# A change to a kernel

A Trainium2 kernel in raw Bass. Each change is traced through the code before it is run; then its result is given, and at the end why.

## The inputs

From the reference program:

~~~python
kernel_name = 'mk_gps_d1_gnn_r8_3a47c1'
~~~

The reference program's inputs, by name, type and shape:

~~~text
x: float32 [6250, 256]
src: int32 [200000]
dst: int32 [200000]
L0_gnn_W: float32 [256, 256]
L0_gnn_att_src: float32 [8, 32]
L0_gnn_att_dst: float32 [8, 32]
L0_gnn_bias: float32 [256]
L0_gnn_gamma: float32 [256]
L0_gnn_beta: float32 [256]
L0_mix_Wq: float32 [4, 256, 256]
L0_mix_Wk: float32 [4, 256, 256]
L0_mix_Wv: float32 [4, 256, 256]
L0_mix_Wo: float32 [4, 256, 256]
L0_mix_bo: float32 [4, 256]
L0_mix_ln1_g: float32 [4, 256]
L0_mix_ln1_b: float32 [4, 256]
L0_mix_W1: float32 [4, 256, 1024]
L0_mix_b1: float32 [4, 1024]
L0_mix_W2: float32 [4, 1024, 256]
L0_mix_b2: float32 [4, 256]
L0_mix_ln2_g: float32 [4, 256]
L0_mix_ln2_b: float32 [4, 256]
L0_ffn_gate_w: float32 [256, 8]
L0_ffn_gate_b: float32 [8]
L0_ffn_w1: float32 [8, 256, 1024]
L0_ffn_b1: float32 [8, 1024]
L0_ffn_w2: float32 [8, 1024, 256]
L0_ffn_b2: float32 [8, 256]
~~~

## The kernel

This version passes the check below. Parts that the changes do not touch are left out, as marked.

~~~python
import math
from contextlib import ExitStack
import concourse.bass as bass
from concourse import mybir
F32 = mybir.dt.float32
BF16 = mybir.dt.bfloat16
I32 = mybir.dt.int32
U32 = mybir.dt.uint32
U16 = mybir.dt.uint16
F32R = mybir.dt.float32r
ALU = mybir.AluOpType
ACT = mybir.ActivationFunctionType
AX = mybir.AxisListType
P = 125
D = 256
KC = D // 128
HEADS = 8
DH = D // HEADS
# ... lines 19 to 25 left out
class Kit:
# ... lines 27 to 40 left out
    def sb(self, name, shape, dt=F32):
        return self.ctx.enter_context(self.nc.sbuf_tensor(f"{self.stage}_{name}", shape, dt))
# ... lines 43 to 53 left out
    def ps(self, name, shape, dt=F32):
        return self.ctx.enter_context(self.nc.psum_tensor(f"{self.stage}_{name}", shape, dt))
    def sem(self, name):
        self.sems.append(self.nc.alloc_semaphore(f"{self.stage}_{name}"))
# ... lines 58 to 61 left out
def seen(count):
    return count + 1
# ... lines 64 to 90 left out
def aggregate_stats(dve, chain, mean, var, stats, size):
    even, odd, dev_even, dev_odd = stats[:, :, 1], stats[:, :, 4], stats[:, :, 2], stats[:, :, 5]
    chain.step(dve.tensor_tensor(mean, even, odd, ALU.add))
    chain.step(dve.tensor_tensor(var, even, odd, ALU.subtract))
# ... lines 95 to 103 left out
def split_rest(dve, rest, whole, high):
    return dve.tensor_tensor(rest.bitcast(F32R), whole, high, ALU.subtract)
# ... lines 106 to 108 left out
        last = pe.matmul(out, lhs[a].bitcast(F32R), rhs[b].bitcast(F32R), start=start and i == 0, stop=stop and i == len(order) - 1)
    return last
HALVES = (slice(0, 112), slice(112, P))
# ... lines 112 to 114 left out
def row(vec, parts):
    return vec.rearrange("(a n) -> a n", a=1).broadcast_to([parts, vec.shape[0]])
def prepare(nc, io, dram, keep, NT):
# ... lines 118 to 123 left out
    with ExitStack() as ctx:
        k = Kit(nc, ctx, "prep")
        X, stats, ie = keep["X"], keep["stats"], keep["ie"]
# ... lines 127 to 129 left out
        rstd, shift = k.sb("rstd", [P, NT]), k.sb("shift", [P, NT])
# ... lines 131 to 136 left out
        ps_t = [k.ps(f"ps_t{b}", [128, 4, 128])[:, 0:KC, 0:P] for b in range(RT)]
        ps_h = [k.ps(f"ps_h{b}", [P, 512]) for b in range(RH)]
# ... lines 139 to 143 left out
        before = k.sb("before", [P, 1], I32)
# ... lines 145 to 216 left out
        def _(pool):
# ... lines 218 to 227 left out
            for g, (a, b) in enumerate(PARTS):
                pool.wait_ge(xn_ready, seen(b))
                pool.tensor_tensor(x[:, a:b, :], x[:, a:b, :], X[:, a:b, :], ALU.add).then_inc(sum_ready, 1)
        @block.vector
        def _(dve):
            chain = Chain(dve, dve_done)
            dve.wait_ge(w_loaded, seen(48))
            chain.step(dve.tensor_tensor(w_att[:, :, 0, :], w[:, :, 0:D], att[:, 0:1, :].broadcast_to([128, KC, D]), ALU.mult))
            chain.link(dve.tensor_tensor(w_att[:, :, 1, :], w[:, :, 0:D], att[:, 1:2, :].broadcast_to([128, KC, D]), ALU.mult))
            for kc in range(KC):
                dve.tensor_reduce(w[:, kc, D:W2], w_att[:, kc].rearrange("p a (h e) -> p (a h) e", e=DH), AX.X, ALU.add).then_inc(w_ready, 1)
            for g, (a, b) in enumerate(PARTS):
                part = slice(a, b)
# ... lines 241 to 246 left out
                dve.scalar_tensor_tensor(out=shift[:, part], in0=mean[:, part], scalar=-1.0, in1=rstd[:, part],
# ... lines 248 to 258 left out
            chain.link(dve.tensor_scalar(junk, dst_short[:], first_f[:], 0.0, ALU.is_equal, ALU.add, accum_out=length[:]))
# ... lines 260 to 268 left out
            def count_chunks(t):
                chain.link(dve.tensor_scalar(junk[:, 0:NC], starts[:], keep["node"][:, t:t + 1], 0.0, ALU.is_lt, ALU.add, accum_out=count1[:, t:t + 1]))
            def count_xn(t):
                dve.wait_ge(xn_ready, seen(t + 1))
                dve.bn_stats(stats[:, t, :], X[:, t, :]).then_inc(xn_counted, 1)
# ... lines 274 to 293 left out
        def _(pe):
            pe.wait_ge(ident_ready, seen(1))
            def transposes(t):
# ... lines 297 to 299 left out
                for kc in range(KC):
                    last = pe.transpose(ps_t[t % RT][:, kc, :], X[:, t, kc * 128:(kc + 1) * 128], keep["ident"][0:P, 0:P])
# ... lines 302 to 317 left out
        def _(act):
# ... lines 319 to 321 left out
            def normalise(t):
# ... lines 323 to 325 left out
                act.activation(X[:, t, :], x[:, t, :], ACT.Identity, bias=shift[:, t:t + 1], scale=rstd[:, t:t + 1]).then_inc(xn_ready, 1)
# ... lines 327 to 334 left out
            for s in range(NT + 4):
                if s < NT:
                    normalise(s)
# ... lines 338 to 347 left out
def written_out(layer, n_groups, steps, at_start, at_end, turns=0):
    depth = max((lag for lag, _ in steps), default=0)
    for k in range(max(n_groups + depth, turns)):
        at_start(k)
        for lag, f in steps:
            if 0 <= k - lag < n_groups:
                f(Group(k - lag, 0, k - lag, layer, n_groups))
        at_end(k)
# ... lines 356 to 371 left out
def mix(nc, io, dram, keep, NT):
    N = io["x"].shape[0]
    L, _, FF = io["L0_mix_W1"].shape
    NG = NT // 2
    T2 = 2 * P
    FC = FF // 128
    SCALE = float(DH) ** -0.25
    uses = (NG // 2 + NG % 2, NG // 2)
    E_LOCAL = dram["src"].shape[1]
    with ExitStack() as ctx:
        k = Kit(nc, ctx, "mix")
        X, stats, ie = keep["X"], keep["stats"], keep["ie"]
        (big, hL), (w1, w2, uT) = k.share(
            [("big", [128, NT, D]), ("hL", [128, 2, KC, T2])],
            [("w1", [128, KC, FF]), ("w2", [128, FC, D]), ("uT", [128, 2, FC, T2])])
        kT_all = big[:].rearrange("p t d -> p (t d)")[:, 0:KC * N].rearrange("p (k n) -> p k n", k=KC)
        extra = big[0:P]
        wq, wk, wv, wo = (k.sb(n, [128, KC, D]) for n in ("wq", "wk", "wv", "wo"))
        ln = k.sb("ln", [128, 4, KC])
        bo = big[:].rearrange("p t d -> p (t d)")[:, KC * N:KC * N + D][:, None, :]
        b2 = k.sb("b2", [P, 1, D])
        b1 = k.sb("b1", [128, FC])
        mean, var = k.sb("mean", [P, NT, 1]), k.sb("var", [P, NT])
        rstd = k.sb("rstd", [P, NT, 1])
        rtmp = k.sb("rtmp", [P, 2, NT])
        shifts = k.sb("shifts", [P, NT])
        xhat = k.sb("xhat", [P, 2, 2, D])
        hT = k.sb("hT", [128, 2, KC, T2])
        kexp = k.sb("kexp", [128, 2, KC, T2])
        kt = k.sb("kt", [P, 2, 2, D])
        vt = k.sb("vt", [P, 2, 2, D])
        kmaxs, ksums = k.sb("kmaxs", [128, KC, NG]), k.sb("ksums", [128, KC, NG])
        kmax, kbias = k.sb("kmax", [128, KC]), k.sb("kbias", [128, KC])
        ksum, krec = k.sb("ksum", [128, KC]), k.sb("krec", [128, KC])
        out_ready = k.sem("out_ready")
        passed_sp = k.sem("passed_sp")
        same_head = k.sb("same_head", [128, 4, DH])
# ... lines 409 to 416 stand in the diff
        def tok(bank):
            return bank[0:P, :].rearrange("p (t d) -> p t d", t=2)
        def feat(bank):
            return bank[:, 0:KC * T2].rearrange("p (k n) -> p k n", k=KC)
        pair = lambda name: [k.sem(f"{name}{b}") for b in range(2)]
        x_loaded = k.sem("x_loaded")
# ... lines 423 to 429 stand in the diff
        kbias_ready = k.sem("kbias_ready")
# ... lines 431 to 437 stand in the diff
        down_in_psum, down_taken = pair("down_in_psum"), pair("down_taken")
        bias_added = k.sem("bias_added")
        wf_loaded = k.sem("wf_loaded")
        mix_stored = k.sem("mix_stored")
        E = E_LOCAL * P
        NSTEP = E_LOCAL // STEP
        RING = 3
        got = k.sb("got", [P, RING, STEP, RW])
        got_rows = got[:].rearrange("p b c w -> p (b c w)")[:, 0:NT * CH // 2].bitcast(U16).rearrange("p (t e) -> p t e", e=CH)
        spare = got[:].rearrange("p b c w -> p (b c w)")[:, NT * CH // 2:]
        count2, r1, scat_f, scat_i = (spare[:, i * NT:(i + 1) * NT] for i in range(4))
        scat_i = scat_i.bitcast(U32)
        r0 = spare[:, 4 * NT:5 * NT + 1]
        ad0 = k.sb("ad0", [P, HEADS])
        ad_in, same_in = k.sb("ad_in", [P, 2, STEP, HEADS]), k.sb("same_in", [P, 2, STEP])
        W1 = HEADS * (STEP + 1)
        same_h, ad_h, upto, logit, top, gap = (k.sb(n, [P, HEADS, STEP + 1]) for n in ("same_h", "ad_h", "upto", "logit", "top", "gap"))
        ad_run = upto
        apart = k.sb("apart", [P, W1 + 1])
        kept = k.sb("kept", [P, HEADS])
        carried = k.sb("carried", [P, D + HEADS])
        junk2 = carried[:, 0:CH]
        flat = lambda tile: tile[:].rearrange("p h c -> p (h c)")
        rows_gathered = k.gather_sem("rows_gathered")
        shifted, scattered, ad0_loaded = k.gather_sem("shifted"), k.gather_sem("scattered"), k.gather_sem("ad0_loaded")
        r0_ready, scat_ready, ad_ready = k.sem("r0_ready"), k.sem("scat_ready"), k.sem("ad_ready")
        gathered = [k.gather_sem(f"gathered{b}") for b in range(RING)]
        got_stored = [k.sem(f"got_stored{b}") for b in range(RING)]
        ad_loaded = [k.sem(f"ad_loaded{b}") for b in range(2)]
        edge_done, gap_ready, p_ready, carry_taken, rows_done = (k.sem(n) for n in ("edge_done", "gap_ready", "p_ready", "carry_taken", "rows_done"))
        PHASES = ("keys", "values", "queries", "feed")
        TURNS = {"keys": NG, "values": NG, "queries": NG + 2, "feed": NG + 3}
        AHEAD = {"keys": 2, "values": 0, "queries": 0, "feed": 1}
        SHARES = {"keys": 4, "values": 5, "queries": 3, "feed": 15}
# ... lines 472 to 483 left out
        def _(sp):
            def load_first(l):
# ... lines 486 to 490 left out
                sp.dma_start(bo[:], io["L0_mix_bo"][ds(l, 1)][None].broadcast_to([128, 1, D])).then_inc(wa_loaded, 16)
            def load_feed(l):
# ... lines 493 to 495 left out
                sp.dma_start(b2[:], io["L0_mix_b2"][ds(l, 1)][None].broadcast_to([P, 1, D])).then_inc(wb_loaded, 16)
                sp.dma_start(b1[:], io["L0_mix_b1"][ds(l, 1)].rearrange("l (k p) -> p (l k)", p=128),
                             allow_slow_non_contiguous=True).then_inc(wb_loaded, 16)
            def layer(l):
                wait_apart(sp, res2_done, seen(l * (NG * 2)), passed_sp)
# ... lines 501 to 504 left out
                pipeline(sp, l, NG, [(0, store_h)])
                for b in range(2):
                    wait_apart(sp, h_stored[b], seen((l + 1) * (16 * uses[b])), passed_sp)
                def load_h(g):
                    wait_apart(sp, v_in_psum[g.b], seen(g.m), passed_sp)
                    wait_apart(sp, q_in_psum[g.b], seen(l * uses[g.b]), passed_sp)
                    sp.dma_start(hL[:, g.b], dram["hT"][ds(g.i, 1)].rearrange("g p k n -> p (g k) n")).then_inc(h_loaded[g.b], 16)
                pipeline(sp, l, NG, [(0, load_h)])
                def load_h2(g):
                    wait_apart(sp, q_in_psum[g.b], seen(g.m), passed_sp)
                    wait_apart(sp, v_in_psum[g.b], seen((l + 1) * uses[g.b]), passed_sp)
                    sp.dma_start(hL[:, g.b], dram["hT"][ds(g.i, 1)].rearrange("g p k n -> p (g k) n")).then_inc(h_loaded2[g.b], 16)
                pipeline(sp, l, NG, [(0, load_h2)])
            load_first(0)
            with sp.Fori(0, L - 1, 1) as l:
                layer(l)
                for b in range(2):
                    wait_apart(sp, q_in_psum[b], seen((l + 1) * uses[b]), passed_sp)
# ... lines 523 to 531 left out
            in_halves(sp, dram["mix_out"].rearrange("(t p) d -> p t d", p=P), X, mix_stored)
            sp.wait_ge(mix_stored, seen(32))
        @block.gpsimd
        def _(pool):
            pool.memset(same_head[:], 1.0).then_inc(const_ready, 1)
            pool.wait_ge(const_ready, seen(1))
            pool.affine_select(out=same_head[:], in_=same_head[:], compare_op=ALU.is_ge, fill=0.0,
                               base=0, pattern=[[-DH, 4], [0, DH]], channel_multiplier=1).then_inc(const_ready, 1)
            pool.wait_ge(const_ready, seen(2))
            pool.affine_select(out=same_head[:], in_=same_head[:], compare_op=ALU.is_ge, fill=0.0,
                               base=DH - 1, pattern=[[DH, 4], [0, DH]], channel_multiplier=-1).then_inc(const_ready, 1)
# ... lines 543 to 569 left out
        def layer_norm_stats(dve, chain, g):
            for t in range(2):
                chain.step(dve.bn_stats(stats[:, ds(2 * g.i + t, 1), :], X[:, ds(2 * g.i + t, 1), :]))
        @block.vector
        def _(dve):
            chain = Chain(dve, dve_done)
            edge = Chain(dve, edge_done)
            def edge_start():
# ... lines 578 to 582 left out
                for t in range(NT):
                    edge.link(dve.tensor_scalar(junk2, got_rows[:, t, :], keep["node"][:, t:t + 1], 0.0, ALU.is_lt, ALU.add, accum_out=count2[:, t:t + 1]))
# ... lines 585 to 591 left out
                edge.link(dve.tensor_copy(keep["last"][:], scat_f[:]))
# ... lines 593 to 597 left out
            def wide(row):
                return row[:, :, None].broadcast_to([P, HEADS, DH])
            def edge_logits(s):
                b = s % 2
                dve.wait_ge(ad_loaded[b], seen(32 * (s // 2 + 1)))
                edge.step(dve.tensor_copy(same_h[:, :, 1:], same_in[:, b, None, :].broadcast_to([P, HEADS, STEP])))
# ... lines 604 to 614 left out
                dve.tensor_tensor(gap[:], logit[:], top[:], ALU.subtract).then_inc(gap_ready, 1)
                dve.wait_ge(gap_ready, seen(s + 1))
                edge.link(dve.tensor_copy(logit[:, :, 0:1], top[:, :, STEP:]))
            def edge_weigh(s, c):
# ... lines 619 to 622 left out
                edge.link(dve.tensor_tensor(part[:, :, 0:D].rearrange("p c (h e) -> p c h e", e=DH), part[:, :, 0:D].rearrange("p c (h e) -> p c h e", e=DH),
                                            part[:, :, D:D + HEADS, None].broadcast_to([P, 2, HEADS, DH]), ALU.mult))
            def edge_carry(s):
# ... lines 626 to 629 left out
                edge.step(dve.tensor_tensor(carried[:, 0:D].rearrange("p (h e) -> p h e", e=DH), last[:, 0:D].rearrange("p (h e) -> p h e", e=DH), wide(kept[:]), ALU.mult))
# ... lines 631 to 661 left out
            for l in range(L):
                chain.at(l * per_layer)
                dve.wait_ge(res2_done, seen(l * (2 * NG)))
                aggregate_stats(dve, chain, mean[:, :, 0], var[:], stats, D)
                rsqrt_eps(dve, chain, rstd[:, :, 0], var[:], (rtmp[:, 0, :], rtmp[:, 1, :]))
                for b in range(2):
                    dve.wait_ge(x1T_in_psum[b], seen(l * uses[b]))
                give_shift()
                def key_max(g):
                    dve.wait_ge(k_copied[g.b], seen(g.m + 1))
                    dve.tensor_reduce(kmaxs[:, :, ds(g.i, 1)], kT_all[:, :, ds(g.i * T2, T2)], AX.X, ALU.max).then_inc(kmax_taken[g.b], 1)
                written_out(l, NG, [(0, key_max)], *edges(l, "keys"))
                for b in range(2):
                    dve.wait_ge(kmax_taken[b], seen((l + 1) * uses[b]))
                chain.link(dve.tensor_reduce(kmax[:], kmaxs[:], AX.X, ALU.max))
                dve.tensor_scalar(kbias[:], kmax[:], -SCALE, None, ALU.mult).then_inc(kbias_ready, 1)
                if l == 0:
                    edge_start()
                written_out(l, NG, [], *edges(l, "values"))
                for b in range(2):
                    dve.wait_ge(ctx_done[b], seen((l + 1) * uses[b]))
                for kc in range(KC):
                    last = dve.tensor_tensor(ctxT[:, kc, :], ps[4][:, kc * 128:(kc + 1) * 128],
                                             same_head[:].rearrange("p a b -> p (a b)"), ALU.mult)
                last.then_inc(ctx_ready, 1)
                chain.link(dve.tensor_reduce(ksum[:], ksums[:], AX.X, ALU.add))
                chain.link(dve.reciprocal(krec[:], ksum[:]))
                dve.wait_ge(wm_in_psum, seen(l + 1))
                for kc in range(KC):
                    chain.step(dve.tensor_scalar(wm[:, kc, :], ps[5][:, kc * D:(kc + 1) * D], krec[:, kc:kc + 1], None, ALU.mult))
                dve.wait_ge(wa_loaded, seen((l + 1) * (16 * 7)))
                chain.link(dve.tensor_scalar(bo[:], bo[:], 1.0 / HEADS, None, ALU.mult))
                dve.tensor_tensor(wm[:], wm[:], bo[:].broadcast_to([128, KC, D]), ALU.add).then_inc(wm_ready, 1)
                def per_head(ap):
                    return ap.rearrange("p t (h e) -> p (t h) e", e=DH)
# ... lines 697 to 716 stand in the diff
                        c = Chain(dve, sem)
                        c.at(0)
                        rows = X[:, ds(2 * g.i, 2), :]
                        dve.wait_ge(ready[g.b], seen(g.m + 1))
                        dve.tensor_tensor(rows, tok(ps[banks + g.b]), rows, ALU.add).then_inc(taken[g.b], 1)
                        if bias is None:
                            dve.wait_ge(taken[g.b], seen(g.m + 1))
                        else:
                            dve.wait_ge(taken[g.b], seen(g.m + 1))
                            dve.tensor_tensor(rows, rows, bias[:].broadcast_to([P, 2, D]), ALU.add).then_inc(bias_added, 1)
# ... lines 727 to 733 stand in the diff
                rsqrt_eps(dve, chain, rstd[:, :, 0], var[:], (rtmp[:, 0, :], rtmp[:, 1, :]))
                for b in range(2):
                    dve.wait_ge(xT_in_psum[b], seen((l + 1) * uses[b]))
                give_shift()
                dve.wait_ge(wb_loaded, seen((l + 1) * (16 * 4)))
                written_out(l, NG, [(3, residual(6, down_in_psum, down_taken, b2, res2_done))], *edges(l, "feed"))
            dve.wait_ge(x_loaded, seen(32))
            dve.wait_ge(res2_done, seen(L * NG * 2))
            dve.tensor_tensor(X[:], X[:], extra, ALU.add).then_inc(out_ready, 1)
        @block.tensor
        def _(pe):
            ident = keep["ident"]
            pe.wait_ge(const_ready, seen(3))
            with pe.Fori(0, L, 1) as l:
                def all_of(sems, layers):
                    for b in range(2):
                        pe.wait_ge(sems[b], seen(layers * uses[b]))
                def to_features(bank, src):
                    for kc in range(KC):
                        for t in range(2):
                            last = pe.transpose(feat(bank)[:, kc, t * P:(t + 1) * P], src[:, t, kc * 128:(kc + 1) * 128], ident[0:P, 0:P])
                    return last
                def by_node(bank, lhs, w):
                    for t in range(2):
                        for kc in range(KC):
                            last = pe.matmul(tok(bank)[:, t, :], lhs[:, kc, t * P:(t + 1) * P], w[:, kc, :], start=(kc == 0), stop=(kc == KC - 1))
                    return last
                all_of(h2T_ready, l)
                for f in range(FC // 2):
                    pe.wait_ge(gelu_done[f], seen(l * NG))
                pe.wait_ge(wa_loaded, seen((l + 1) * (16 * 7)))
                def x_transposes(g):
                    pe.wait_ge(xhat_ready[g.b], seen(g.m + 1))
                    pe.wait_ge(hT_ready[g.b], seen(g.m))
                    to_features(ps[g.b], xhat[:, g.b]).then_inc(xT_in_psum[g.b], 1)
                def keys(g):
                    pe.wait_ge(hT_ready[g.b], seen(g.m + 1))
                    pe.wait_ge(k_copied[g.b], seen(g.m))
                    for dc in range(KC):
                        for kc in range(KC):
                            last = pe.matmul(feat(ps[2 + g.b])[:, dc, :], wk[:, kc, dc * 128:(dc + 1) * 128], hT[:, g.b, kc, :],
                                             start=(kc == 0), stop=(kc == KC - 1))
                    last.then_inc(k_in_psum[g.b], 1)
                pipeline(pe, l, NG, [(0, x_transposes), (1, keys)])
                all_of(hT_ready, l + 1)
                all_of(k_copied, l + 1)
                for q in range(2 * KC):
                    pe.matmul(ps[4][:, q * 64:(q + 1) * 64], ident[0:64, :], ident[0:64, 64:128], start=(q == 0), stop=False, skip_group_check=True)
                def kv(g):
                    pe.wait_ge(kexp_ready[g.b], seen(g.m + 1))
                    pe.wait_ge(k_ready[g.b], seen(g.m))
                    for t in range(2):
                        for kc in range(KC):
                            last = pe.transpose(tok(ps[g.b])[:, t, kc * 128:(kc + 1) * 128], kexp[:, g.b, kc, t * P:(t + 1) * P], ident[:])
                    last.then_inc(kx_in_psum[g.b], 1)
                    pe.wait_ge(h_loaded[g.b], seen((g.m + 1) * 16))
                    pe.wait_ge(v_ready[g.b], seen(g.m))
                    by_node(ps[2 + g.b], hL[:, g.b], wv).then_inc(v_in_psum[g.b], 1)
                def context(g):
                    pe.wait_ge(k_ready[g.b], seen(g.m + 1))
                    pe.wait_ge(v_ready[g.b], seen(g.m + 1))
                    for t in range(2):
                        for kc in range(KC):
                            half = slice(kc * 128, (kc + 1) * 128)
                            last = pe.matmul(ps[4][:, half], vt[:, g.b, t, half], kt[:, g.b, t, half], start=False, stop=False, skip_group_check=True)
                    last.then_inc(ctx_done[g.b], 1)
                pipeline(pe, l, NG, [(0, kv), (1, context)])
                pe.wait_ge(ctx_ready, seen(l + 1))
                for kc in range(KC):
                    last = pe.matmul(ps[5][:, kc * D:(kc + 1) * D], ctxT[:, kc, :], wo[:, kc, :], start=True, stop=True)
                last.then_inc(wm_in_psum, 1)
                all_of(k_ready, l + 1)
                all_of(v_ready, l + 1)
                all_of(down_taken, l)
                def q_transposes(g):
                    pe.wait_ge(q_ready[g.b], seen(g.m + 1))
                    pe.wait_ge(qT_ready[g.b], seen(g.m))
# ... lines 811 to 817 stand in the diff
                    pe.wait_ge(attn_taken[g.b], seen(g.m))
# ... lines 819 to 825 stand in the diff
                def x1_transposes(g):
                    pe.wait_ge(xhat2_ready[g.b], seen(g.m + 1))
                    pe.wait_ge(h2T_ready[g.b], seen(g.m))
                    to_features(ps[g.b], xhat[:, g.b]).then_inc(x1T_in_psum[g.b], 1)
                def down(g):
                    pe.wait_ge(down_taken[g.b], seen(g.m))
                    n = pe.snap(l * NG + g.i)
                    for f in range(FC // 2):
                        pe.wait_ge(gelu_done[f], seen(n + 1))
                    for t in range(2):
                        for f in range(FC):
                            last = pe.matmul(tok(ps[6 + g.b])[:, t, :], uT[:, g.b, f, t * P:(t + 1) * P], w2[:, f, :], start=(f == 0), stop=(f == FC - 1))
                    last.then_inc(down_in_psum[g.b], 1)
                def up(g):
                    pe.wait_ge(h2T_ready[g.b], seen(g.m + 1))
                    n = pe.snap(l * NG + g.i)
                    for f in range(FC):
                        if f % 2 == 0:
                            pe.wait_ge(gelu_done[f // 2], seen(n))
                        for kc in range(KC):
                            last = pe.matmul(feat(ps[2 + f // 2])[:, f % 2, :], w1[:, kc, f * 128:(f + 1) * 128], hT[:, g.b, kc, :], start=(kc == 0), stop=(kc == KC - 1))
                        if f % 2:
                            last.then_inc(up_in_psum[f // 2], 1)
                pe.wait_ge(wf_loaded, seen((l + 1) * 32))
                pipeline(pe, l, NG, [(0, x1_transposes), (1, up), (2, down)])
        @block.scalar
        def _(act):
            def edge_inputs(s):
                b = s % 2
                act.dma_start(ad_in[:, b], dram["ad_edge"].rearrange("(p c) h -> p c h", p=P)[:, s * STEP:(s + 1) * STEP, :]).then_inc(ad_loaded[b], 16)
                act.dma_start(same_in[:, b], dram["same"].rearrange("(p c) -> p c", p=P)[:, s * STEP:(s + 1) * STEP]).then_inc(ad_loaded[b], 16)
            edge_out = dram["edge_out"].rearrange("(p c) w -> p c w", p=P)
            def edge_store(s):
                act.wait_ge(rows_done, seen(s + 1))
                in_halves(act, edge_out[:, s * STEP:(s + 1) * STEP, :], got[:, s % RING], got_stored[s % RING])
            def edge_exp(s):
                b = s % RING
                act.wait_ge(gap_ready, seen(s + 1))
                act.activation(kept[:], gap[:, :, 0], ACT.Exp)
                act.activation(got[:, b, :, D + HEADS:RW].rearrange("p c h -> p h c"), top[:, :, 1:], ACT.Copy)
                act.activation(got[:, b, :, D:D + HEADS].rearrange("p c h -> p h c"), gap[:, :, 1:], ACT.Exp).then_inc(p_ready, 1)
# ... lines 867 to 877 left out
            for l in range(L):
                def all_of(sems, layers):
                    for b in range(2):
                        act.wait_ge(sems[b], seen(layers * uses[b]))
                act.wait_ge(wa_loaded, seen((l + 1) * (16 * 7)))
                for f in range(FC // 2):
                    act.wait_ge(up_in_psum[f], seen(l * NG))
                all_of(down_in_psum, l)
                def norm(ready, done):
                    def f(g):
                        act.wait_ge(done[g.b], seen(g.m))
                        for t in range(2):
                            last = act.activation(xhat[:, g.b, t:t + 1, :], X[:, ds(2 * g.i + t, 1), :], ACT.Identity,
                                                  bias=shifts[:, ds(2 * g.i + t, 1)], scale=rstd[:, ds(2 * g.i + t, 1), 0])
# ... lines 892 to 894 left out
                def take_hT(which, in_psum, done, ready):
                    def f(g):
                        act.wait_ge(in_psum[g.b], seen(g.m + 1))
                        done(g)
                        for kc in range(KC):
                            last = act.activation(hT[:, g.b, kc, :], feat(ps[g.b])[:, kc, :], ACT.Identity,
                                                  bias=ln[:, which + 1, kc:kc + 1], scale=ln[:, which, kc:kc + 1])
                        last.then_inc(ready[g.b], 1)
                    return f
                def hT_stored(g):
                    act.wait_ge(k_in_psum[g.b], seen(g.m))
                    act.wait_ge(h_stored[g.b], seen(g.m * 16))
                def copy_k(g):
                    act.wait_ge(k_in_psum[g.b], seen(g.m + 1))
                    act.activation(kT_all[:, :, ds(g.i * T2, T2)], feat(ps[2 + g.b]), ACT.Copy).then_inc(k_copied[g.b], 1)
                written_out(l, NG, [(0, norm(xhat_ready, xT_in_psum)), (1, take_hT(0, xT_in_psum, hT_stored, hT_ready)), (2, copy_k)], *exps(l, "keys"))
                all_of(attn_in_psum, l)
                all_of(qT_in_psum, l)
                all_of(k_copied, l + 1)
                act.wait_ge(kbias_ready, seen(l + 1))
                def exp_k(g):
                    act.wait_ge(kx_in_psum[g.b], seen(g.m))
                    for kc in range(KC):
                        last = act.activation(kexp[:, g.b, kc, None, :], kT_all[:, kc:kc + 1, ds(g.i * T2, T2)], ACT.Exp, bias=kbias[:, kc:kc + 1], scale=SCALE,
                                              accum_out=ksums[:, kc, ds(g.i, 1)])
                    last.then_inc(kexp_ready[g.b], 1)
                def take_v(g):
                    act.wait_ge(v_in_psum[g.b], seen(g.m + 1))
                    act.wait_ge(ctx_done[g.b], seen(g.m))
                    act.activation(vt[:, g.b], tok(ps[2 + g.b]), ACT.Copy).then_inc(v_ready[g.b], 1)
                def take_k(g):
                    act.wait_ge(kx_in_psum[g.b], seen(g.m + 1))
                    act.wait_ge(ctx_done[g.b], seen(g.m))
                    act.activation(kt[:, g.b], tok(ps[g.b]), ACT.Copy).then_inc(k_ready[g.b], 1)
                for b in range(2):
                    act.wait_ge(q_exped[b], seen(l * uses[b]))
                written_out(l, NG, [(0, exp_k), (1, take_k), (1, take_v)], *exps(l, "values"))
                all_of(ctx_done, l + 1)
                all_of(kx_in_psum, l + 1)
                def take_qT(g):
                    act.wait_ge(qT_in_psum[g.b], seen(g.m + 1))
# ... lines 936 to 944 stand in the diff
                if l == 0:
                    act.wait_ge(ad_ready, seen(1))
                    edge_inputs(0)
                written_out(l, NG, [(2, take_qT), (0, exp_q)], *exps(l, "queries"))
                all_of(k_in_psum, l + 1)
                for b in range(2):
                    act.wait_ge(h_stored[b], seen((l + 1) * (16 * uses[b])))
                act.wait_ge(wb_loaded, seen((l + 1) * (16 * 4)))
                all_of(down_in_psum, l)
                def h2T_used(g):
                    if g.i >= 2:
                        act.wait_ge(up_in_psum[FC // 2 - 1], seen(l * NG + g.i - 1))
                def gelu(g):
                    n = l * NG + g.i
                    act.wait_ge(down_in_psum[g.b], seen(g.m))
                    for f in range(FC // 2):
                        act.wait_ge(up_in_psum[f], seen(n + 1))
                        for h in range(2):
                            last = act.activation(uT[:, g.b, 2 * f + h, :], feat(ps[2 + f])[:, h, :], ACT.Gelu, bias=b1[:, 2 * f + h:2 * f + h + 1])
                        last.then_inc(gelu_done[f], 1)
                act.wait_ge(shift_ready, seen(2 * l + 2))
                written_out(l, NG, [(0, norm(xhat2_ready, x1T_in_psum)), (1, take_hT(2, x1T_in_psum, h2T_used, h2T_ready)), (2, gelu)], *exps(l, "feed"))
            edge_store(NSTEP - 1)
            for b in range(RING):
                act.wait_ge(got_stored[b], seen(32 * len(range(b, NSTEP, RING))))
def settle(nc, io, dram, keep, NT):
    E = io["src"].shape[0]
    EL = E // P
    PIECES = 5
    PT = NT // PIECES
    with ExitStack() as ctx:
        k = Kit(nc, ctx, "set")
        acc, own = keep["acc"], keep["self"]
        rows = k.sb("rows", [P, NT, RW])
# ... lines 979 to 994 left out
        scale = k.sb("scale", [P, 2, HEADS])
# ... lines 996 to 999 left out
        ps_s = [k.ps(f"ps_s{i}", [128, 512]) for i in range(KC)]
        ps_f = [k.ps(f"ps_f{i}", [128, 512]) for i in range(KC)]
        ps_m, ps_d = k.ps("ps_m", [P, 512]), k.ps("ps_d", [P, 512])
        ps_c = k.ps("ps_c", [P, 512])
# ... lines 1004 to 1010 left out
        def by_head(ap):
            return ap.rearrange("p t (h e) -> p t h e", e=DH)
        @block.sync
        def _(sp):
            sp.dma_start(ends[:], out.rearrange("(p c) w -> p c w", p=P)[:, EL - 1, :]).then_inc(n["ends_loaded"], 16)
            for tile, c in ((firsts, 0), (lasts, EL - 1)):
                sp.dma_start(tile[:], io["dst"].rearrange("(a p c) -> a p c", a=1, p=P)[:, :, c].broadcast_to([HEADS, P]),
# ... lines 1018 to 1021 left out
        def _(pool):
# ... lines 1023 to 1025 left out
            pool.affine_select(out=spread[:], in_=spread[:], compare_op=ALU.is_ge, fill=0.0, base=0,
                               pattern=[[128, KC], [1, 128]], channel_multiplier=-DH).then_inc(n["spread_ready"], 1)
            pool.wait_ge(n["spread_ready"], seen(2))
            pool.affine_select(out=spread[:], in_=spread[:], compare_op=ALU.is_ge, fill=0.0, base=DH - 1,
                               pattern=[[-128, KC], [-1, 128]], channel_multiplier=DH).then_inc(n["spread_ready"], 1)
# ... lines 1031 to 1037 left out
        def _(dve):
# ... lines 1039 to 1056 left out
            step(tt(gap[:, 0, :], run_top[:, 0:P], run_top[:, 1:P + 1], ALU.subtract))
            link(tt(gap[:, 1, :], top_t[:, 0:P], run_top[:, 1:P + 1], ALU.subtract))
# ... lines 1059 to 1077 left out
            step(tt(scale[:, 0, :], heads_in[:, D + HEADS:], both[:], ALU.subtract))
            tt(scale[:, 1, :], carry[:, D + HEADS:], both[:], ALU.subtract).then_inc(n["fix_gap"], 1)
            dve.wait_ge(n["fix_scale"], seen(1))
            for i, tile in enumerate((heads_in, carry)):
                step(tt(tile[:, 0:D].rearrange("p (h e) -> p h e", e=DH), tile[:, 0:D].rearrange("p (h e) -> p h e", e=DH),
                        scale[:, i, :, None].broadcast_to([P, HEADS, DH]), ALU.mult))
                step(tt(tile[:, D:D + HEADS], tile[:, D:D + HEADS], scale[:, i, :], ALU.mult))
# ... lines 1085 to 1088 left out
            for i in range(PIECES):
                part = slice(i * PT, (i + 1) * PT)
                def wide(ap):
                    return ap[:, part, :, None].broadcast_to([P, PT, HEADS, DH])
                dve.wait_ge(gathered[i], 16 * PT)
                r_top = rows[:, part, D + HEADS:]
                link(tt(r_top, r_top, keep["empty"][:, part, None].broadcast_to([P, PT, HEADS]), ALU.add))
                link(tt(top[:, part], r_top, z_own[:, part], ALU.max))
                step(tt(gaps[:, 0, part], r_top, top[:, part], ALU.subtract))
                tt(gaps[:, 1, part], z_own[:, part], top[:, part], ALU.subtract).then_inc(n["own_gap"], 1)
# ... lines 1099 to 1101 left out
                link(dve.reciprocal(den[:, part], den[:, part]))
# ... lines 1103 to 1130 left out
        def _(act):
            act.wait_ge(n["gap_ready"], seen(1))
            act.activation(fade[:], gap[:], ACT.Exp).then_inc(n["fade_ready"], 1)
            act.wait_ge(n["fix_gap"], seen(1))
            act.activation(scale[:], scale[:], ACT.Exp).then_inc(n["fix_scale"], 1)
            for i in range(PIECES):
                part = slice(i * PT, (i + 1) * PT)
                act.wait_ge(n["own_gap"], seen(i + 1))
                act.activation(w[:, :, part], gaps[:, :, part], ACT.Exp).then_inc(n["own_scale"], 1)
def combine_and_route(nc, io, dram, keep, NT, CAP, SLOTS):
    N = io["x"].shape[0]
    NX = io["L0_ffn_gate_w"].shape[1]
    PIECES = -(-NX * SLOTS * D // (128 * 2048))
    with ExitStack() as ctx:
# ... lines 1145 to 1158 left out
        total, upto = k.sb("total", [P, NT, NX]), k.sb("upto", [P, NT, NX])
# ... lines 1160 to 1162 left out
        ps_sum, ps_sq = k.ps("ps_sum", [P, 512]), k.ps("ps_sq", [P, 512])
        ps_t = [k.ps(f"ps_t{b}", [128, 4, 128])[:, 0:KC, 0:P] for b in range(2)]
        ps_gate, ps_pos, ps_tot = k.ps("ps_gate", [P, 512]), k.ps("ps_pos", [P, 512]), k.ps("ps_tot", [P, 512])
# ... lines 1166 to 1170 left out
        pair = lambda name: [k.sem(f"{name}{b}") for b in range(2)]
        h_copied, hT_in_psum, hT_ready, gate_done = pair("h_copied"), pair("hT_in_psum"), pair("hT_ready"), pair("gate_done")
# ... lines 1173 to 1210 left out
        def _(dve):
# ... lines 1212 to 1214 left out
            def by_row(ap):
                return ap[:, None, :].broadcast_to([P, NT, D])
# ... lines 1217 to 1224 left out
            tt(acc[:, :, 0:D], acc[:, :, 0:D], by_row(mean[:]), ALU.subtract).then_inc(n["centred"], 1)
# ... lines 1226 to 1238 left out
            with dve.Fori(0, NT, 1) as t:
                ts(rows[:, ds(t, 1), 0:D], acc[:, ds(t, 1), 0:D], ln_mean[:, ds(t, 1), 0], rstd[:, ds(t, 1), 0],
                   ALU.subtract, ALU.mult).then_inc(n["h_ready"], 1)
            for b in range(2):
                dve.wait_ge(gate_done[b], seen(NT // 2))
            def by_token(ap):
                return ap[:, :, None].broadcast_to([P, NT, NX])
            link(tt(logits[:], ps_gate[:, 0:NT * NX].rearrange("p (t x) -> p t x", x=NX), gate_b[:].broadcast_to([P, NT, NX]), ALU.add))
            link(dve.tensor_reduce(col["top"][:], logits[:], AX.X, ALU.max))
            tt(logits[:], logits[:], by_token(col["top"]), ALU.subtract).then_inc(n["e_in"], 1)
            dve.wait_ge(n["e_out"], seen(1))
            link(dve.tensor_reduce(col["sum"][:], e[:], AX.X, ALU.add))
            link(dve.tensor_reduce(col["top"][:], e[:], AX.X, ALU.max))
            link(dve.reciprocal(col["rec"][:], col["sum"][:]))
            link(tt(hot[:], e[:], by_token(col["top"]), ALU.is_lt))
            link(stt(out=hot[:], in0=hot[:], scalar=float(NX), in1=expert_no[:].broadcast_to([P, NT, NX]), op0=ALU.mult, op1=ALU.add))
            link(dve.tensor_reduce(col["pick"][:], hot[:], AX.X, ALU.min))
            tt(hot[:], expert_no[:].broadcast_to([P, NT, NX]), by_token(col["pick"]), ALU.is_equal).then_inc(n["hot_ready"], 1)
            link(tt(col["rec"][:], col["rec"][:], col["top"][:], ALU.mult))
            dve.wait_ge(n["pos_in_psum"], seen(1))
            link(dve.tensor_copy(total[:], ps_tot[:, 0:NT * NX].rearrange("p (t x) -> p t x", x=NX)))
            for x in range(NX):
                c.step(dve.tensor_tensor_scan(upto[:, :, x], ones_row[:], total[:, :, x], 0.0, ALU.mult, ALU.add))
            c.after()
            link(tt(upto[:], upto[:], total[:], ALU.subtract))
# ... lines 1264 to 1266 left out
            link(dve.tensor_reduce(col["pos"][:], upto[:], AX.X, ALU.add))
# ... lines 1268 to 1305 left out
        def _(act):
# ... lines 1307 to 1318 left out
            act.activation(e[:], logits[:], ACT.Exp).then_inc(n["e_out"], 1)
def experts(nc, io, dram, keep, TILE, SLOTS):
    NX, _, FF = io["L0_ffn_w1"].shape
# ... lines 1322 to 1326 left out
    with ExitStack() as ctx:
# ... lines 1328 to 1332 left out
        tok, tokT = k.sb("tok", [TILE, 2, 2, D]), k.sb("tokT", [128, 2, KC, T2])
# ... lines 1334 to 1337 left out
        ps_t = [k.ps(f"ps_t{b}", [128, 512])[:, 0:KC * T2].rearrange("p (k n) -> p k n", k=KC) for b in range(2)]
        ps_u = [k.ps(f"ps_u{f}", [128, 512])[:, 0:KC * T2].rearrange("p (k n) -> p k n", k=2) for f in range(FC // 2)]
        ps_y = [k.ps(f"ps_y{b}", [128, 512])[0:TILE].rearrange("p (t d) -> p t d", t=2) for b in range(2)]
        pair = lambda name: [k.sem(f"{name}{b}") for b in range(2)]
        w_loaded = k.sem("w_loaded")
        b_loaded, tok_loaded, tokT_in_psum, tokT_ready = pair("b_loaded"), pair("tok_loaded"), pair("tokT_in_psum"), pair("tokT_ready")
        u_in_psum, relu_done = ([k.sem(f"{n}{f}") for f in range(FC // 2)] for n in ("u_in_psum", "relu_done"))
        w_high_done, w_split, tok_high_done, tok_split = pair("w_high_done"), pair("w_split"), pair("tok_high_done"), pair("tok_split")
        u_high_done, u_split = ([k.sem(f"{n}{f}") for f in range(FC // 2)] for n in ("u_high_done", "u_split"))
        y_in_psum, y_ready, y_stored = pair("y_in_psum"), pair("y_ready"), pair("y_stored")
# ... lines 1348 to 1374 left out
        def _(sp):
            def load(c):
                sp.wait_ge(tokT_in_psum[c.b], seen(c.m))
                sp.dma_start(tok[:, c.b], buf[ds(c.i, 1)].rearrange("c p t d -> p (c t) d")).then_inc(tok_loaded[c.b], 16)
# ... lines 1379 to 1385 left out
        def _(dve):
            def take(c):
# ... lines 1388 to 1391 left out
                dve.tensor_tensor(y[:, c.b], ps_y[c.b], b2[:, c.wb].broadcast_to([TILE, 2, D]), ALU.add).then_inc(y_ready[c.b], 1)
# ... lines 1393 to 1409 left out
            def split_u(c):
# ... lines 1411 to 1413 left out
                def rest(f):
                    dve.wait_ge(u_high_done[f], seen(c.i + 1))
                    quarter = slice(2 * f, 2 * f + 2)
# ... lines 1417 to 1426 left out
        def _(pe):
            def transposes(c):
                pe.wait_ge(tok_loaded[c.b], seen((c.m + 1) * 16))
                pe.wait_ge(tokT_ready[c.b], seen(c.m))
                for kc in range(KC):
                    for t in range(2):
                        last = pe.transpose(ps_t[c.b][:, kc, t * TILE:(t + 1) * TILE], tok[:, c.b, t, kc * 128:(kc + 1) * 128], keep["ident"][0:TILE, 0:TILE])
# ... lines 1434 to 1456 left out
        def _(act):
# ... lines 1458 to 1461 left out
            def load_biases(x, slot):
# ... lines 1463 to 1465 left out
                act.dma_start(b2[:, slot], io["L0_ffn_b2"][one][None].broadcast_to([TILE, 1, D])).then_inc(b_loaded[slot], 16)
# ... lines 1467 to 1480 left out
            def relu(c):
                act.wait_ge(b_loaded[c.wb], seen((c.wm + 1) * 32))
                for f in range(FC // 2):
                    act.wait_ge(u_in_psum[f], seen(c.i + 1))
                    act.wait_ge(u_split[(f + 2) % (FC // 2)], seen(c.i + (f >= 2)))
                    for h in range(2):
                        last = act.activation(u_raw[:, f % 2, h, :], ps_u[f][:, h, :], ACT.Relu, bias=b1[:, c.wb, 2 * f + h:2 * f + h + 1])
# ... lines 1488 to 1491 left out
def collect(nc, io, dram, keep, NT, out):
    with ExitStack() as ctx:
# ... lines 1494 to 1515 left out
        def _(act):
            for g in range(NT // 2):
                act.wait_ge(gathered[g], 32)
                for t in (2 * g, 2 * g + 1):
                    last = act.activation(got[:, t, :], got[:, t, :], ACT.Copy, scale=keep["weight"][:, t:t + 1])
# ... lines 1521 to 1549 left out
def graph_block_kernel(nc, io, out):
# ... lines 1551 to 1553 left out
    NX = io["L0_ffn_gate_w"].shape[1]
    CAP = max(1, -(-5 * N // (4 * NX)))
    TILE = -(-CAP // 8)
# ... lines 1557 to 1573 left out
    with ExitStack() as ctx:
# ... lines 1575 to 1581 left out
            "last": k.sb("last", [P, NT], U32),
# ... lines 1583 to 1587 left out
        with ExitStack() as span:
            tokens = Kit(nc, span, "tok")
            keep["X"] = tokens.sb("X", [P, NT, D])
# ... lines 1591 to 1620 left out
~~~

## The check

Each version is built for the chip and then run in the instruction-level simulator with its race detector on. The run must end, and the outputs must be finite and agree with the reference within bounds. A version can fail by a data race, a semaphore race, a deadlock, NaN or inf, wrong values, a read of memory that it has not written, or a refusal by the build. The simulator fills memory that was never written with NaN and refuses most reads of bytes that still belong to an earlier tile.

## Change 1, to the kernel above

~~~diff
--- before.py
+++ after.py
@@ -409,8 +409,7 @@
         ctxT = k.sb("ctxT", [128, KC, 128])
         wm = k.sb("wm", [128, KC, D])
         qmax = k.sb("qmax", [P, 2 * HEADS])
-        qsum, qrec = k.sb("qsum", [P, 2 * HEADS]), k.sb("qrec", [P, 2 * HEADS])
-        qs = kt
+        qbias, qsum, qrec = (k.sb(n, [P, 2, 2 * HEADS]) for n in ("qbias", "qsum", "qrec"))
         qe = vt
         qT = kexp
         ps = [k.ps(f"ps{i}", [128, 512]) for i in range(8)]
@@ -423,7 +422,7 @@
         wa_loaded, wb_loaded = k.sem("wa_loaded"), k.sem("wb_loaded")
         dve_done, shift_ready = k.sem("dve_done"), k.sem("shift_ready")
         res1_done, res2_done = k.sem("res1_done"), k.sem("res2_done")
-        q_max_taken, q_summed, q_inverted = pair("q_max_taken"), pair("q_summed"), pair("q_inverted")
+        q_max_taken, q_inverted = pair("q_max_taken"), pair("q_inverted")
         const_ready = k.sem("const_ready")
         xhat_ready, xT_in_psum, hT_ready, h_stored = pair("xhat_ready"), pair("xT_in_psum"), pair("hT_ready"), pair("h_stored")
         k_in_psum, kmax_taken, k_copied = pair("k_in_psum"), pair("kmax_taken"), pair("k_copied")
@@ -431,7 +430,7 @@
         h_loaded, kexp_ready, kx_in_psum, k_ready = pair("h_loaded"), pair("kexp_ready"), pair("kx_in_psum"), pair("k_ready")
         v_in_psum, v_ready, ctx_done = pair("v_in_psum"), pair("v_ready"), pair("ctx_done")
         ctx_ready, wm_in_psum, wm_ready = k.sem("ctx_ready"), k.sem("wm_in_psum"), k.sem("wm_ready")
-        h_loaded2, q_in_psum, q_shifted, q_exped, q_ready = (pair(n) for n in ("h_loaded2_", "q_in_psum", "q_shifted", "q_exped", "q_ready"))
+        h_loaded2, q_in_psum, q_bias_ready, q_exped, q_ready = (pair(n) for n in ("h_loaded2_", "q_in_psum", "q_bias_ready", "q_exped", "q_ready"))
         qT_in_psum, qT_ready, attn_in_psum, attn_taken = pair("qT_in_psum"), pair("qT_ready"), pair("attn_in_psum"), pair("attn_taken")
         xhat2_ready, x1T_in_psum, h2T_ready = pair("xhat2_ready"), pair("x1T_in_psum"), pair("h2T_ready")
         up_in_psum, gelu_done = ([k.sem(f"{n}{f}") for f in range(FC // 2)] for n in ("up_in_psum", "gelu_done"))
@@ -697,20 +696,16 @@
                 def largest(g):
                     dve.wait_ge(q_in_psum[g.b], seen(g.m + 1))
                     dve.tensor_reduce(qmax[:], per_head(tok(ps[g.b])), AX.X, ALU.max).then_inc(q_max_taken[g.b], 1)
-                def shift(g):
+                def bias(g):
                     dve.wait_ge(q_max_taken[g.b], seen(g.m + 1))
                     dve.wait_ge(q_exped[g.b], seen(g.m))
-                    dve.tensor_tensor(per_head(qs[:, g.b]), per_head(tok(ps[g.b])), qmax[:, :, None].broadcast_to([P, 2 * HEADS, DH]),
-                                      ALU.subtract).then_inc(q_shifted[g.b], 1)
-                def total(g):
+                    dve.tensor_scalar(qbias[:, g.b], qmax[:], -SCALE, None, ALU.mult).then_inc(q_bias_ready[g.b], 1)
+                def invert(g):
                     dve.wait_ge(q_exped[g.b], seen(g.m + 1))
-                    dve.tensor_reduce(qsum[:], per_head(qe[:, g.b]), AX.X, ALU.add).then_inc(q_summed[g.b], 1)
-                def invert(g):
-                    dve.wait_ge(q_summed[g.b], seen(g.m + 1))
-                    dve.reciprocal(qrec[:], qsum[:]).then_inc(q_inverted[g.b], 1)
+                    dve.reciprocal(qrec[:, g.b], qsum[:, g.b]).then_inc(q_inverted[g.b], 1)
                 def normalise(g):
                     dve.wait_ge(q_inverted[g.b], seen(g.m + 1))
-                    dve.tensor_tensor(per_head(qe[:, g.b]), per_head(qe[:, g.b]), qrec[:, :, None].broadcast_to([P, 2 * HEADS, DH]),
+                    dve.tensor_tensor(per_head(qe[:, g.b]), per_head(qe[:, g.b]), qrec[:, g.b, :, None].broadcast_to([P, 2 * HEADS, DH]),
                                       ALU.mult).then_inc(q_ready[g.b], 1)
                 def residual(banks, ready, taken, bias, sem):
                     def f(g):
@@ -727,7 +722,7 @@
                             dve.wait_ge(bias_added, seen(l * NG + g.i + 1))
                         layer_norm_stats(dve, c, g)
                     return f
-                written_out(l, NG, [(1, total), (0, largest), (1, invert), (0, shift), (1, normalise), (2, residual(6, attn_in_psum, attn_taken, None, res1_done))],
+                written_out(l, NG, [(0, largest), (0, bias), (1, invert), (1, normalise), (2, residual(6, attn_in_psum, attn_taken, None, res1_done))],
                             *edges(l, "queries"))
                 dve.wait_ge(res1_done, seen((l + 1) * (2 * NG)))
                 aggregate_stats(dve, chain, mean[:, :, 0], var[:], stats, D)
@@ -811,7 +806,7 @@
                     to_features(ps[2 + g.b], qe[:, g.b]).then_inc(qT_in_psum[g.b], 1)
                 def queries(g):
                     pe.wait_ge(h_loaded2[g.b], seen((g.m + 1) * 16))
-                    pe.wait_ge(q_shifted[g.b], seen(g.m))
+                    pe.wait_ge(q_exped[g.b], seen(g.m))
                     by_node(ps[g.b], hL[:, g.b], wq).then_inc(q_in_psum[g.b], 1)
                 def attend(g):
                     pe.wait_ge(qT_ready[g.b], seen(g.m + 1))
@@ -819,7 +814,7 @@
                     pe.wait_ge(wm_ready, seen(l + 1))
                     by_node(ps[6 + g.b], qT[:, g.b], wm).then_inc(attn_in_psum[g.b], 1)
                 pipeline(pe, l, NG, [(2, q_transposes), (0, queries), (2, attend)])
-                all_of(q_shifted, l + 1)
+                all_of(q_exped, l + 1)
                 all_of(qT_ready, l + 1)
                 all_of(attn_taken, l + 1)
                 pe.wait_ge(wb_loaded, seen((l + 1) * (16 * 4)))
@@ -936,9 +931,14 @@
                     act.wait_ge(attn_in_psum[g.b], seen(g.m))
                     act.activation(qT[:, g.b], feat(ps[2 + g.b]), ACT.Copy).then_inc(qT_ready[g.b], 1)
                 def exp_q(g):
-                    act.wait_ge(q_shifted[g.b], seen(g.m + 1))
+                    act.wait_ge(q_bias_ready[g.b], seen(g.m + 1))
                     act.wait_ge(qT_in_psum[g.b], seen(g.m))
-                    act.activation(qe[:, g.b], qs[:, g.b], ACT.Exp, scale=SCALE).then_inc(q_exped[g.b], 1)
+                    act.wait_ge(q_inverted[g.b], seen(g.m))
+                    for i in range(2 * HEADS):
+                        t, head = i // HEADS, slice(i % HEADS * DH, (i % HEADS + 1) * DH)
+                        last = act.activation(qe[:, g.b, t, head], tok(ps[g.b])[:, t, head], ACT.Exp, bias=qbias[:, g.b, i:i + 1], scale=SCALE,
+                                              accum_out=qsum[:, g.b, i:i + 1])
+                    last.then_inc(q_exped[g.b], 1)
                 all_of(kexp_ready, l + 1)
                 act.dma_start(w1[:], io["L0_mix_W1"][l].rearrange("(k p) n -> p k n", p=128)).then_inc(wf_loaded, 16)
                 act.dma_start(w2[:], io["L0_mix_W2"][l].rearrange("(k p) n -> p k n", p=128)).then_inc(wf_loaded, 16)
~~~

### Trace

1. Hunks in order.
 - Allocation: `qs = kt` goes. `qbias`, `qsum`, `qrec` become `[P, 2, 16]`, one half per parity. `qmax` stays a single `[P, 16]`.
 - Semaphores: pair `q_summed` goes.
 - Semaphores: pair `q_shifted` is replaced by `q_bias_ready`.
 - Vector: `shift` becomes `bias`, `total` goes, and `invert` and `normalise` index by `g.b`.
 - Vector order: `largest(0), bias(0), invert(1), normalise(1), residual(2)`; `total` no longer leads the turn.
 - Tensor: `queries` waits on `q_exped` instead of `q_shifted`.
 - Tensor: the closing `all_of` changes in the same way.
 - Scalar: `exp_q` reads `ps[g.b]` itself in 16 activations with bias and `accum_out`, and gains a wait on `q_inverted`.

2. Allocation. Three tiles of 2·16·4 = 128 bytes replace two of 64, so growth is 256 bytes per partition. The total cannot be formed from the printed lines, and the growth is small. Do any uses of `qs`, `q_summed` or `q_shifted` survive? None does in the printed lines; the left-out lines cannot be judged.

3. Values. The old result was exp(SCALE·(q − max)). The new one is exp(SCALE·q + qbias) with `qbias = -SCALE * qmax`. The Trainium skill's page "ScalarE: Activation LUTs" gives func(scale·in + bias), so both agree. Index i runs 0..15: i = 0 gives t = 0, columns 0:32; i = 7 gives t = 0, columns 224:256; i = 8 gives t = 1, columns 0:32; i = 15 gives t = 1, columns 224:256. `per_head` flattens (t h), so `qmax` column i is t·8 + h, the same numbering. Each `accum_out` column is the sum over 32 exponentials, as `total` produced.

4. Operand legality. The input is `[P, 32]` fp32 in PSUM, the output `[P, 32]` in SBUF, bias and accumulator `[P, 1]`. ScalarE may read PSUM. `exp_k` already pairs a pointer bias with `accum_out` in the same form. Does the accumulator carry over from one activation to the next? `exp_k` issues one per kc into separate `ksums` columns, and the values hold in the passing version, so each call yields its own sum.

5. PSUM bank `ps[g.b]`. `queries(g)` writes it; `largest(g)` reads it after `q_in_psum`; `bias(g)` waits `q_max_taken[g.b], seen(g.m + 1)` and only then increments `q_bias_ready`; `exp_q(g)` waits for that. VectorE's read has therefore completed before ScalarE's begins. The next writer, `queries(g+2)`, waits `q_exped[g.b], seen(g.m)`. For g = 0 in layer 0 this is the zero count; for g = 2 it is the completion of `exp_q(0)`. While ScalarE reads bank 0, VectorE's `largest(1)` reads bank 1, and the residual uses 6 and 7. `x1_transposes` writes banks 0 and 1 after `all_of(q_exped, l + 1)`. No two engines meet in one bank.

6. `qbias`. Writer `bias(g)`; reader `exp_q(g)`; next writer `bias(g+2)` waits `q_exped[g.b], seen(g.m)`. Ordered in both directions.

7. `qsum` and `qrec`. ScalarE writes `qsum[:, b]`; `invert(g)` waits `q_exped[g.b], seen(g.m + 1)`. Rewriting by `exp_q(g+2)` waits `act.wait_ge(q_inverted[g.b], seen(g.m))`, so the reciprocal has read it. `qrec[:, b]` is read by `normalise(g)` and rewritten by `invert(g+2)`, which waits for `exp_q(g+2)`. That one waits for `qT_in_psum` of g, reached only after `q_ready` of g, so the read is complete.

8. `qe`, which is `vt`. `exp_q(g)` overwrites it once `qT_in_psum[g.b], seen(g.m)` shows the transposes finished. For g = 0 and 1 the earlier readers are the context matmuls, closed by `all_of(ctx_done, l + 1)`. `normalise(g)` follows `invert(g)`, which waited for the exponentials; the increment sits on the last of 16, and ScalarE's queue is strict FIFO.

9. `kt` without its alias. `take_k` still waits on `ctx_done`; the remaining wait on `q_exped` before the values phase is merely surplus for `kt`. Nothing else printed touches that tile but the `context` matmuls, which raise `ctx_done`.

10. `qmax`, the tile left single. `bias(k)` reads it and `largest(k+1)` overwrites it, both on VectorE. Formerly `total(k)` stood ahead of `largest(k+1)` and waited on `q_exped`, which followed `shift(k)`. That wait has moved behind. Middle trip, k = 5: after `bias(5)` come `invert(4)` and `normalise(4)`, the latter waiting on `q_inverted`, incremented by an instruction issued after `bias(5)`; in a FIFO engine this covers it. First trip, k = 0: there is no `invert(-1)`. `largest(1)` waits only on `q_in_psum[1]`, which does not depend on `bias(0)`. The printed lines place no completion wait between them, and what `edges(l, "queries")` adds at the turn boundary is left out.

11. Is that pair a fault? It is a read followed by a write on the same engine. The page "VectorE: DVE Perf Modes" shows a same-engine read-after-write going stale; for a later write over an earlier read it reports no such failure. A 16-element read issued first, followed by a reduction over 512 inputs, keeps its values. The printed `wait_ge(gap_ready, ...)` before `logit` is overwritten does show this kernel guarding one such pair, so the race detector's view of it stays open. This is a possible race, not a certain one.

12. Deadlock. `exp_q(2)` needs `invert(0)`, which VectorE issues in turn 1 after `bias(1)`; `bias(1)` needs only `largest(1)`. `exp_q(2)` also needs `q_transposes(0)`, which the tensor engine issues in turn 2 before `queries(2)` and which needs `normalise(0)` of turn 1. `queries(2)` needs `exp_q(0)`. `attend(0)` needs `take_qT(0)`, which the scalar list places before `exp_q(2)` in turn 2. At the end, turns NG and NG+1 drain the same chain. No cycle forms.

13. Semaphore counts. Each of `q_bias_ready`, `q_exped` and `q_inverted` gains one increment per group on its parity, from one engine only. The totals after a layer are `uses[b]`, which `all_of(q_exped, l + 1)` expects.

14. Weighing. Values, banks, counts and progress all close. The riskiest new access across engines is ScalarE's direct read of `ps[g.b]`, closed by `pe.wait_ge(q_exped[g.b], seen(g.m))`. The open item is `qmax` at the first turn, which would surface as a data race if same-engine write-after-read is flagged and the edge work adds no wait. The forecast is a pass, with that as the main doubt.

Verdict before the run: it passes the check (chance of passing: 62 in 100).

### Result

The version failed with a data race.

~~~text
RaceCondition: Single-core race (core 0)
WRITE(mix_qmax) without proper synchronization with prior op READ(mix_qmax) which is DVE instruction #1787, but this WRITE is only synchronized with DVE instructions through #1786.
Prior Instruction I-10190 : DVE TensorScalarPtr wait:S[mix_q_exped0]>=14 out=[dt.float32@mix_qbias_set:[[32, 125], [1, 16]]] in=[dt.float32@mix_qmax_set:[[16, 125], [1, 16]], -0.42044820762685725] op0=AluOpType.mult reverse0=False op1=AluOpType.bypass reverse1=False apply_transpose=False is_tensor_scalar_addr=False is_scalar_tensor_tensor=False is_tensor_tensor_scan=False negate_second_output=False  update:S[mix_q_bias_ready0]++1
Current Instruction I-10192 : DVE TensorReduce wait:S[mix_q_in_psum1]>=14 out=[dt.float32@mix_qmax_set:[[16, 125], [1, 16]]] in=[dt.float32@mix_ps1_set:[[512, 125], [32, 16], [1, 32]]] op=AluOpType.max axis=AxisListType.X  update:S[mix_q_max_taken1]++1
~~~

## Trying a fix

Step 10 found it. The READ is `bias`, on parity 0 (`q_exped0>=14`, instruction #1787); the WRITE is the next `largest`, on parity 1 (`q_in_psum1>=14`), synchronized only through #1786. `qmax` needs a completion wait between them; `q_bias_ready`, waited right after `bias`, covers every later `largest`.

~~~diff
--- before.py
+++ after.py
@@ -701,4 +701,5 @@
                     dve.wait_ge(q_exped[g.b], seen(g.m))
                     dve.tensor_scalar(qbias[:, g.b], qmax[:], -SCALE, None, ALU.mult).then_inc(q_bias_ready[g.b], 1)
+                    dve.wait_ge(q_bias_ready[g.b], seen(g.m + 1))
                 def invert(g):
                     dve.wait_ge(q_exped[g.b], seen(g.m + 1))
~~~

The new wait holds VectorE until `bias(g)` has read `qmax`, so `largest(g+1)` is ordered after it, in the first turn too. Its count is reached by the instruction just before it, and the next increment on that parity, by `bias(g+2)`, comes after the wait. No cycle, space or extra increment arises. The remaining doubt is a second fault that the stop hid, though the other tiles of the query phase are ordered in both directions. Chance of passing: 90 in 100.

The patched version passed the check.

The pass confirms that the missing order on `qmax` was the fault and that nothing further fails this check; the patched version was not run on a chip. The patch cures it with a real completion wait. It gives up VectorE issuing past `bias` before it completes, in middle turns too, where `normalise` already waited. A wait at the head of `largest`, on the previous group's `q_bias_ready`, would serve as well.

## Why change 1 failed

The deciding rule comes from the message: this DVE write to `qmax` must be synchronized with the earlier DVE read of it, and issue order does not count. Before the change the list began `(1, total)`, whose wait on `q_exped` came after `shift`, the old reader of `qmax`, and ahead of the next `largest`.

Harm on a chip is not settled: the measured VectorE hazard is read-after-write, and this is a write after a read. Why layer 0 was not reported is not shown.

The trace in hindsight. Step 10 found the pair and the first-turn gap exactly; step 11 then talked it down, and step 14 forecast a pass. Step 11 leaned on issue order and on a measured hazard of another kind, a read after a write. Neither supplies the completion wait that the check asks for.

The printed code already guarded such a pair. `dve.wait_ge(gap_ready, seen(s + 1))` stands between a VectorE read of `logit` and a VectorE write to it. Step 11 cited that line and gave it too little weight.

Step 10 worked the first turn without naming a layer. The waits of 14 point to the first turn of a later layer, likely layer 1, where the gap it found also stands.

To carry over. When a change reorders or removes a stage of a software pipeline on one engine, check each single-buffered tile in every turn, above all the first and last, where some stages are absent: a VectorE write that replaces a tile without reading it, as `largest` does with `qmax`, needs a completion wait or an explicit drain after an earlier VectorE read of that tile for this checker, and issue order does not supply it.
